# Six-block residual network with attention, cross-attention, routed experts and gated recurrence

A Trainium2 kernel in raw Bass, and a series of changes to it. Each change is traced through the code, then its result is given.

The kernel carries a residual `X` through six blocks, with each engine's queue written by hand in one `nc.Block()` and ordered only by semaphores. In the normalised blocks DVE normalises into `XN`, PE transposes it into `PS[0]` to `PS[3]`, ACT copies it to `XT`, PE multiplies by the weights, and DVE adds the result to `X`. Extra products listed in `SIDE` (keys, values, combined weights and one sum needed later) pass through `PS[6]` and `PS[7]` at named points, handed over by `side_mm` and `side_out`. Block 3 forms 24 products of `WA` in four pairs of PSUM banks; ACT reads two of every three and DVE the third, and `sig` and `iv_done` tell PE when a pair is free. The recurrence that follows is scanned by DVE, and PE multiplies its states by `WMIX` into all eight banks.

## The inputs

The reference program's inputs, by name, type and shape:

~~~text
x: float32 [8, 100, 256]
ctx_1024: float32 [8, 361, 256]
mask_BxS2_ik1: int32 [8, 361]
mask_BxS2_bk0: bool [8, 361]
L0_attn_Wq: float32 [256, 256]
L0_attn_bq: float32 [256]
L0_attn_Wk: float32 [256, 256]
L0_attn_bk: float32 [256]
L0_attn_Wv: float32 [256, 256]
L0_attn_bv: float32 [256]
L0_attn_Wo: float32 [256, 256]
L0_attn_bo: float32 [256]
L0_attn_pos_emb: float32 [1, 16, 250]
L0_xattn_Wq: float32 [256, 256]
L0_xattn_bq: float32 [256]
L0_xattn_Wk: float32 [256, 256]
L0_xattn_bk: float32 [256]
L0_xattn_Wv: float32 [256, 256]
L0_xattn_bv: float32 [256]
L0_ffn_Wr: float32 [256, 8]
L0_ffn_br: float32 [8]
L0_ffn_W1: float32 [8, 256, 256]
L0_ffn_b1: float32 [8, 256]
L0_ffn_W2: float32 [8, 256, 256]
L0_ffn_b2: float32 [8, 256]
L1_attn_W_aiv: float32 [256, 3072]
L1_attn_decay_bias: float32 [1024]
L1_attn_W_mix: float32 [1024, 256]
L1_attn_b_mix: float32 [256]
L1_xattn_Wq: float32 [256, 256]
L1_xattn_bq: float32 [256]
L1_xattn_Wk: float32 [256, 256]
L1_xattn_bk: float32 [256]
L1_xattn_Wv: float32 [256, 256]
L1_xattn_bv: float32 [256]
L1_xattn_Wo: float32 [256, 256]
L1_xattn_bo: float32 [256]
L1_ffn_weight: float32 [256, 256]
~~~

## The kernel

This version passes the check below. Parts that the changes do not touch are left out, as marked.

~~~python
from contextlib import ExitStack
import numpy as np
import concourse.bass as bass
from concourse import mybir
F32 = mybir.dt.float32
BF16 = mybir.dt.bfloat16
I32 = mybir.dt.int32
U32 = mybir.dt.uint32
U8 = mybir.dt.uint8
ALU = mybir.AluOpType
ACT = mybir.ActivationFunctionType
AX = mybir.AxisListType
B, T, D = 8, 100, 256
S = 361
H, DK = 16, 16
E = 8
N = B * T
CAP = N // E
P = 128
KT = D // P
HH = P // DK
G = 2
GB = B // G
GC = GB * T
EPS = 1e-5
MASKED = -1e30
REC = 1024
RT = REC // P
CHUNK = 64
TP = T + 1
FLOOR = 1e-10
NPOS = B + 1
SJ = [(0, 121), (121, 121), (242, 119)]
NJ = len(SJ)
PARTS = [(0, 0), (0, 1), (0, 2), (1, 0), (1, 1), (2, 0)]
ROW_MASK = len(PARTS) * DK
ROW_MAX = ROW_MASK + 1
KROWS = ROW_MAX + 3
HG = 4
VW = DK + 1
KSLOTS = 4
PSLOTS = 4
C_BQ0, C_BK0, C_BV0, C_BQX, C_BK1, C_BQ1, C_BV1, C_DEC, C_B1 = 0, 2, 4, 6, 8, 10, 12, 14, 22
NCB = C_B1 + 2 * E
R_BO0, R_BVX, R_BMIX, R_BO1 = range(4)
ROWBIAS = {0: R_BO0, 1: R_BVX, 3: R_BMIX, 4: R_BO1}
NBLOCKS = 6
def build(nc, a, out):
    ctx = ExitStack()
    with ctx:
        def sb(name, shape, dt=F32):
            return ctx.enter_context(nc.sbuf_tensor(name, shape, dt))
        def sem(name):
            return ctx.enter_context(nc.semaphore(name))
        def dram(name, shape, dt=F32):
            return nc.dram_tensor(name, shape, dt, kind="Internal").ap()
        PP = [ctx.enter_context(nc.psum_tensor(f"banks{i}", [P, 2, 512], F32)) for i in range(4)]
        PS = [PP[i // 2][:, i % 2] for i in range(8)]
        X = sb("X", [T, B, D])
        XN = sb("XN", [T, B, D])
        XT = sb("XT", [P, KT, N])
# ... lines 62 to 68 left out
        PICK = sb("PICK", [P, HG * VW])
# ... lines 70 to 73 left out
        CB = sb("CB", [P, NCB])
        RB = sb("RB", [T, 4, D])
        BR = sb("BR", [T, E])
# ... lines 77 to 79 left out
        DD = sb("DD", [P, B])
        CF = sb("CF", [P, NPOS])
        MW = 24 + HH + 24
        M = sb("M", [P, MW])
        PEM = sb("PEM", [P, NPOS, MW])
        SELT = sb("SELT", [P, B * KT, P])
        W0 = sb("W0", [P, 4, KT, D])
        WMIX = W0[:].rearrange("p a k d -> p (a k) d")
        WX = sb("WX", [P, 3, KT, D])
        WQK = sb("WQK", [P, KT, D])
        W4 = sb("W4", [P, 4, KT, D])
        WR = sb("WR", [P, KT, E])
        WF = sb("WF", [P, KT, D])
        WN = sb("WN", [P, KT, D])
# ... lines 94 to 101 left out
        CT = sb("CT", [P, KT, B * S])
        small = sb("small", [T, 14 * B * E])
        RA = sb("RA", [P, 8200])
        RBG = sb("RBG", [P, 2 * 3 * REC])
        RC = sb("RC", [P, 6500])
        RV = sb("RV", [P, B * NJ * H * VW])
# ... lines 108 to 121 left out
        KP = [part(RA, 5124 + 1083 * i, 3, KT, S, dt=BF16) for i in range(2)]
        PB = [part(RC, 800 * i, B, T) for i in range(5)]
        GA = part(RC, 4000, B, T)
        AC = part(RC, 4800, B, T)
        AL = part(RC, 5600, B, T)
        MX = part(RC, 6400, T)
        RS = part(RA, 7290, T)
        QKV = [part(RV, 1600 * i, KT, N) for i in range(3)]
        CN = part(RBG, 0, NJ, B, D)
        QK = part(RC, 0, KT, N)
        PX = [part(RC, 1600 + 364 * i, S) for i in range(2)]
        PT1 = [part(RC, 2400 + 300 * i, NJ, T) for i in range(2)]
        PC = part(RC, 3000, KT, N)
        W1 = part(RA, 0, E, KT, D)
        W2 = part(RA, 4096, E, KT, D)
        HT = [part(RC, 200 * i, KT, CAP) for i in range(2)]
        EO = part(RC, 400, E, D)
        B2 = part(RC, 2448, E, D)
        WA = part(RBG, 0, KT, 3 * REC)
        DEC = part(RA, 0, RT, B, TP)
        UU = part(RC, 0, RT, B, TP)
        CTF = CT[:].rearrange("p k s -> p (k s)")
        SQ = [part(CTF, 808 * i, B, TP) for i in range(4)]
        CD = part(CTF, 808 * 4, B, TP)
        BT = [part(CTF, 808 * (5 + i), B, TP) for i in range(2)]
        V4 = part(RV, 0, B * NJ, H, VW)
        KS = [part(r, H * S // 2 * i, H, S, dt=BF16) for r in (RA, RBG) for i in range(2)]
        QS = part(RC, 0, H, N, dt=BF16)
        P4 = [part(CTF, 1600 * i, H * T) for i in range(3)] + [
            part(SELT[:].rearrange("p a b -> p (a b)"), 0, H * T)]
        QW = part(CTF, 4800, KT, GC)
        QP = part(WX[:].rearrange("p a k d -> p (a k d)"), 0, 3, KT, GC, dt=BF16)
        NM = sb("NM", [T, 2, H])
        NP = sb("NP", [T, 2, 3, H], BF16)
        NT = [sb(f"NT{i}", [3 * H, T], BF16) for i in range(2)]
        ONT = PS[7][:, 0:KT * T].rearrange("p (k t) -> p k t", k=KT)
        Y4 = PS[7][:, KT * T:KT * T + D]
        NPT = PS[7][0:3 * H, 460:460 + T // 2].bitcast(BF16)
        OS = part(WQK[:].rearrange("p k d -> p (k d)"), 0, HG * T)
        RC4 = sb("RC4", [T, H])
        ON = zrow[:].rearrange("p (h d) -> p h d", h=H)
        OT = [part(PEM[:].rearrange("p n x -> p (n x)"), KT * T * i, KT, T) for i in range(2)]
        def tiny(i, n=B * E):
            return small[:, i * B * E:i * B * E + n]
        def tbe(i):
            return tiny(i).rearrange("p (b e) -> p b e", b=B)
        def tb(i):
            return tiny(i, B)
# ... lines 170 to 283 left out
            def __init__(self, eng, semaphore):
                self.eng, self.sem, self.n = eng, semaphore, 0
            def __call__(self, ins):
                self.n += 1
                ins.then_inc(self.sem, 1)
                self.eng.wait_ge(self.sem, self.n)
        SIDE = ([("qk", 0)] + [("k", b) for b in range(3)] + [("f", 0)] + [("k", b) for b in range(3, B)]
                + [("v", b) for b in range(B)])
        SIDE_AT = {"qkv": 1, "cope": 3, "cope2": 4, "ln1": 6, "b1_0": 7, "b1_1": 8, "b1_3": 9, "b1_5": 10,
                   "b1_7": 11, "ln2": 12, "router": 13, "route": 16, "gather": 18}
        def side_items(point, done):
            n = SIDE_AT.get(point, 0)
            items = list(range(done[0], n))
            done[0] = max(done[0], n)
            return items
        UNITS = [(s, k) for odd in range(2) for k in range(KT) for s in range(odd, B, 2)]
        POOL_UNITS = [u for u in range(len(UNITS)) if u % 4 == 3]
        DVE_UNITS = [u for u in range(len(UNITS)) if u % 4 != 3]
        PSLOT = {u: i % 3 for i, u in enumerate(DVE_UNITS)} | {u: 3 + i % 2 for i, u in enumerate(POOL_UNITS)}
        SUM_POOL = [u for u in range(2 * B) if u % 3 == 1]
        SUM_DVE = [u for u in range(2 * B) if u % 3 != 1]
        SSLOT = {u: i % 3 for i, u in enumerate(SUM_DVE)} | {u: 3 + i % 2 for i, u in enumerate(SUM_POOL)}
        PAIRS = H // 2
        UNITS4 = HG * NJ
        TICKS = 2 * PAIRS
        PLAN = ([("maxima", 2 * i, i) for i in range(PAIRS)]
# ... lines 310 to 314 left out
        PLAN_END = TICKS * (B - 1) + 60
        ORDER = ("parts", "sums_tr", "normalise", "out_tr", "out_mm", "maxima", "scores", "weighted",
                 "os_evac", "add")
        def run_block4(**own):
            for tick in range(PLAN_END):
                for name in ORDER:
                    for n, at, x in PLAN:
                        b = (tick - at) // TICKS
                        if n == name and name in own and (tick - at) % TICKS == 0 and 0 <= b < B:
                            own[name](b, x)
        def load_queries(queue, g, i):
            queue.wait_ge(q_st[g][i], 16)
            for r, (_, qp) in enumerate(PARTS):
                if qp == i:
                    queue.dma_start(QS[DK * r:DK * r + DK, :, GC * g:GC * g + GC],
                                    q_parts[qp, :, GC * g:GC * g + GC].rearrange("(h d) s -> d h s", d=DK)
                                    ).then_inc(qs_ld[g], 16)
        def load_maxima(queue, b, i):
            queue.dma_start(QS[ROW_MAX + i:ROW_MAX + i + 1, :, b * T:b * T + T],
                            NT[b % 2][H * i:H * i + H]).then_inc(nm_ld[i == 2][b % 2], 16)
        def aiv_pair(i):
            return (i + 2) % 4
        def y_before(L):
            return B * (L - (1 if L > 2 else 0))
        def sum_keys(dve, v, u, used, done_sem):
            dve.wait_ge(used, u + 1)
            v.tensor_reduce(O0[:, u % KT, (u // KT) * T:(u // KT) * T + T],
                            PB[SSLOT[u]].rearrange("p s t -> p t s"), AX.X, ALU.add).then_inc(done_sem, 1)
        block = ctx.enter_context(nc.Block())
        @block.sync
        def _(sp):
# ... lines 346 to 349 left out
            def weights(dst, names, s):
                for i, n in enumerate(names):
                    sp.dma_start(dst[:, i], a[n].rearrange("(k p) n -> p k n", p=P)).then_inc(s, 16)
# ... lines 353 to 385 left out
            sp.dma_start(W2, a["L0_ffn_W2"].rearrange("e (k p) n -> p e k n", p=P)).then_inc(ld["w2"], 16)
            sp.dma_start(WMIX, a["L1_attn_W_mix"].rearrange("(k p) n -> p k n", p=P)).then_inc(ld["wmix"], 16)
            sp.wait_ge(x_new, 2 * B)
            sp.dma_start(B2, a["L0_ffn_b2"].unsqueeze(0).broadcast_to([P, E, D])).then_inc(ld["b2"], 16)
            sp.dma_start(WA, a["L1_attn_W_aiv"].rearrange("(k p) n -> p k n", p=P)).then_inc(ld["wa"], 16)
            sp.wait_ge(scat, 16 * B)
            for g in range(G):
# ... lines 393 to 411 left out
            def zero_rows(rows, n):
                z = zeros_d.rearrange("a b -> (a b)").bitcast(BF16)[0:H * n]
                return z.rearrange("(o h n) -> o h n", o=1, h=H).broadcast_to([rows, H, n])
            def store_queries(g, i):
                sp.dma_start(q_parts[i, :, GC * g:GC * g + GC].rearrange("(k p) n -> p k n", p=P),
                             QP[:, i]).then_inc(q_st[g][i], 16)
            sp.wait_ge(zero_st, 32)
            sp.wait_ge(ones_st, 16)
            sp.wait_ge(mask_st, 16)
            sp.wait_ge(aiv_mm, 3 * RT)
            load_keys(2)
            load_keys(3)
            sp.wait_ge(state, RT)
            load_keys(0)
            load_keys(1)
            sp.wait_ge(y_mm, 3 * B)
            sp.dma_start(QS[ROW_MASK:ROW_MASK + 1].rearrange("p h n -> p (h n)"),
                         ones_d.rearrange("a b -> (a b)")[0:H * N].unsqueeze(0)).then_inc(qs_one, 16)
# ... lines 430 to 456 left out
        def _(pool):
            gp = nc.gpsimd
            link = Link(pool, pool_link)
            NQ = ALU.not_equal
# ... lines 461 to 474 left out
            def rsqrt(L):
                for g in range(G):
                    pool.wait_ge(var_ready, G * L + g + 1)
                    gp.tensor_tensor(rstd[:, GB * g:GB * g + GB], ve[:, GB * g:GB * g + GB], mhalf[:],
                                     ALU.pow).then_inc(rstd_ready, 1)
# ... lines 480 to 493 left out
            def bias(L):
                if L in ROWBIAS:
                    pool.wait_ge(xn_ready, B * L + B)
                    pool.wait_ge(ld["rows"], 32)
                    gp.tensor_tensor(X[:], X[:], RB[:, ROWBIAS[L]].unsqueeze(1).broadcast_to([T, B, D]),
                                     ALU.add).then_inc(bias_added, 1)
            def split_key(b):
                if b >= 2:
                    pool.wait_ge(k_st[b % 2], 16 * 3 * (b // 2))
                pool.wait_ge(side_out, SIDE.index(("k", b)) + 1)
                k32, parts = K32[b % 2], KP[b % 2]
                link(gp.tensor_tensor(k32, k32, parts[:, 0], ALU.subtract))
                link(gp.tensor_copy(parts[:, 1], k32))
                gp.tensor_tensor(parts[:, 2], k32, parts[:, 1], ALU.subtract).then_inc(k_split, 1)
# ... lines 508 to 554 left out
            for b in range(B):
                pool.wait_ge(xg_ready, b + 1)
                gp.indirect_dma_start(
                    slots_in, bass.IndirectOffsetOnAxis(ap=tb(11).bitcast(U32)[:, b:b + 1], axis=0),
                    XN[:, b, :], None, bounds_check=N - 1, oob_is_err=False).then_inc(scat, 16)
            pool.wait_ge(eo_st, 16 * E // 2)
            pool.wait_ge(xst_ready, 4)
# ... lines 562 to 566 left out
            rsqrt(3)
            pool.wait_ge(side_mm, len(SIDE))
            gp.memset(DEC[:, :, :, 0:1], 0.0)
            gp.memset(UU[:, :, :, 0:1], 0.0)
# ... lines 571 to 600 left out
        def _(act):
            sc = nc.scalar
            link = Link(act, act_link)
            done = [0]
            def xt_out(tr, first, ready, groups=range(G)):
                for g in groups:
                    act.wait_ge(tr, first + g + 1)
                    sc.activation(XT[:, :, GC * g:GC * g + GC], PP[g][:, :, 0:GC], ACT.Copy
                                  ).then_inc(ready, KT)
            def side(point):
                for i in side_items(point, done):
                    kind, b = SIDE[i]
                    act.wait_ge(side_mm, i + 1)
                    if kind == "qk":
                        act.wait_ge(ld["cb"], 16)
                        sc.activation(WQK[:].rearrange("p k d -> p (k d)"), PS[6][:], ACT.Copy)
                        sc.activation(BQ16[:], PS[7][:, 0:KT], ACT.Copy, scale=1 / 16)
                        sc.activation(BQ4[:], CB[:, C_BQ1:C_BQ1 + KT], ACT.Copy, scale=1 / 4
                                      ).then_inc(side_out, 1)
                    elif kind == "k":
                        if b >= 2:
                            act.wait_ge(k_split, b - 1)
                        if b >= 2:
                            act.wait_ge(k_st[b % 2], 16 * 3 * (b // 2))
                        for k in range(KT):
                            c = CB[:, C_BK1 + k:C_BK1 + k + 1]
                            sc.activation(K32[b % 2][:, k], PS[6 + k][:, 0:S], ACT.Identity, bias=c)
                            ins = sc.activation(KP[b % 2][:, 0, k], PS[6 + k][:, 0:S], ACT.Identity, bias=c)
                        ins.then_inc(side_out, 1)
                    elif kind == "f":
                        sc.activation(fs[:, 1:2], PS[7][:, 0:1], ACT.Copy).then_inc(side_out, 1)
                    else:
                        act.wait_ge(v_ones, 1)
                        d = V4[:, NJ * b:NJ * b + NJ, :, 0:DK]
                        n0, n2 = SJ[0][1], SJ[2][1]
                        sc.activation(d[0:n0, 0:2], PS[6][0:n0, :].rearrange("p (j h d) -> p j h d", j=2, h=H),
                                      ACT.Copy)
                        sc.activation(d[0:n2, 2], PS[7][0:n2, 0:D].rearrange("p (h d) -> p h d", h=H),
                                      ACT.Copy).then_inc(side_out, 1)
            xt_out(xn_tr, 0, xt_ready)
            act.wait_ge(ld["cb"], 16)
            for i in range(12):
                w, g, m = i // 4, i // 2 % 2, i % 2
                c = (C_BK0, C_BQ0, C_BV0)[w] + m
                act.wait_ge(qkv_mm, i + 1)
                sc.activation(QKV[w][:, m, GC * g:GC * g + GC], PS[4 + i % 2][:, 0:GC], ACT.Identity,
                              bias=CB[:, c:c + 1]).then_inc(qkv_out, 1)
            side("qkv")
            act.wait_ge(prod_used, len(UNITS))
            for g in range(G):
                ins = sc.activation(GA[:, GB * g:GB * g + GB], PS[g][:, 0:GC].rearrange("p (s t) -> p s t", s=GB),
                                    ACT.Sigmoid, scale=0.25)
            ins.then_inc(gates, 1)
            act.wait_ge(consts, 2)
            act.wait_ge(pos_ready, 1)
            at = 0
            for n in range(1, B):
                sc.activation(R0[:, at:at + (B - n) * T], GA[:, 0:B - n].rearrange("p s t -> p (s t)"),
                              ACT.Relu, bias=negn[:, n:n + 1]).then_inc(relus, 1)
                at += (B - n) * T
            side("cope")
            act.wait_ge(shifted, 1)
            sc.activation(AL, AL, ACT.Exp).then_inc(exp0, 1)
            side("cope2")
            xt_out(xn_tr, G, xt_ready, [0])
            side("ln1")
            xt_out(xn_tr, G, xt_ready, [1])
            for i in range(4):
                g, m = i // 2, i % 2
                act.wait_ge(qk_mm, i + 1)
                sc.activation(QK[:, m, GC * g:GC * g + GC], PS[4 + m][:, 0:GC], ACT.Identity,
                              bias=BQ16[:, m:m + 1], scale=1 / 16).then_inc(qk_out, 1)
            for i in range(B + 1):
# ... lines 674 to 679 left out
                if i >= 1:
# ... lines 681 to 683 left out
                        act.wait_ge(pc_mm, b - 1)
                    n0, n2 = SJ[0][1], SJ[2][1]
                    bank = PS[2][:, 0:NJ * T].rearrange("p (j t) -> p j t", j=NJ)
                    sc.activation(PT1[b % 2][0:n0, 0:2], bank[0:n0, 0:2], ACT.Copy).then_inc(pt_out, 1)
                    sc.activation(PT1[b % 2][0:n2, 2], bank[0:n2, 2], ACT.Copy).then_inc(pt_out, 1)
                side(f"b1_{i}")
            xt_out(xn_tr, 2 * G, xt_ready, [0])
            side("ln2")
            xt_out(xn_tr, 2 * G, xt_ready, [1])
            side("router")
            act.wait_ge(rt_shift, 1)
            sc.activation(tiny(3), tiny(2), ACT.Exp).then_inc(rt_exp, 1)
            side("route")
            xt_out(xs_tr, 0, xst_ready)
            for e in range(E):
                act.wait_ge(h_mm, e + 1)
# ... lines 700 to 705 left out
                ins.then_inc(h_out, 1)
            side("gather")
            xt_out(xn_tr, 3 * G, xt_ready)
            act.wait_ge(pads, 1)
            for j in range(RT):
                for w, dst in ((0, DEC), (1, UU)):
                    i = 3 * j + w
                    act.wait_ge(aiv_mm, i + 1)
                    for g in range(G):
                        src = PS[2 * aiv_pair(i) + g][:, 0:GC].rearrange("p (b t) -> p b t", b=GB)
                        o = dst[:, j, GB * g:GB * g + GB, 1:TP]
                        if w == 0:
                            ins = sc.activation(o, src, ACT.Sigmoid, bias=CB[:, C_DEC + j:C_DEC + j + 1])
                        else:
                            ins = sc.activation(o, src, ACT.Sigmoid)
                    ins.then_inc(sig, 1)
                if j % 4 == 3:
# ... lines 723 to 726 left out
            for i in range(4):
                g, m = i // 2, i % 2
                if m == 0:
                    xt_out(xn_tr, 4 * G, xt_ready, [g])
                act.wait_ge(q4_mm, i + 1)
                if i == 2:
# ... lines 733 to 735 left out
                    act.wait_ge(q_st[0][2], 16)
                sc.activation(QW[:, m], PS[4 + m][:, 0:GC], ACT.Identity, bias=BQ4[:, m:m + 1], scale=1 / 4)
                sc.activation(QP[:, 0, m], PS[4 + m][:, 0:GC], ACT.Identity, bias=BQ4[:, m:m + 1],
                              scale=1 / 4).then_inc(q4_out, 1)
            def exps(b, u):
# ... lines 741 to 749 left out
            def parts_out(b, _):
                act.wait_ge(np_tr, b + 1)
                if b >= 2:
                    act.wait_ge(nm_ld[0][b % 2], 16 * 2 * (b // 2))
                    act.wait_ge(nm_ld[1][b % 2], 16 * (b // 2))
                sc.activation(NT[b % 2][:], NPT, ACT.Copy).then_inc(np_out, 1)
            def os_evac(b, _):
                act.wait_ge(pv_mm, UNITS4 * (b + 1))
                if b >= 1:
                    act.wait_ge(os_tr, b)
                sc.activation(OS, PS[6][:, 0:HG * T], ACT.Copy).then_inc(os_out, 1)
            def ot_evac(b, _):
                act.wait_ge(on_tr, b + 1)
                if b >= 2:
                    act.wait_ge(y_mm, y_before(4) + b - 1)
                for k in range(KT):
                    c = C_BV1 + k
                    ins = sc.activation(OT[b % 2][:, k], ONT[:, k], ACT.Identity, bias=CB[:, c:c + 1])
                ins.then_inc(ot_out, 1)
# ... lines 769 to 771 left out
        def _(pe):
            mm = nc.tensor.matmul
            done = [0]
            def transposes(first, g, tr=xn_tr):
                for j in range(GB):
                    b = GB * g + j
                    if first is not None:
                        pe.wait_ge(xn_ready, first + b + 1)
                    for k in range(KT):
                        ins = nc.tensor.transpose(PS[2 * g + k][:, j * T:j * T + T],
                                                  XN[:, b, k * P:(k + 1) * P], identf[0:T, 0:T])
                ins.then_inc(tr, 1)
            def project(r, lhs, rhs, bank):
                if bank is None:
                    bank = PS[4 + r % 2]
                    if r >= 2:
                        pe.wait_ge(x_new, r - 1)
                for k in range(KT):
                    ins = mm(bank[0:T, 0:D], lhs(k), rhs(k), start=(k == 0), stop=(k == KT - 1))
                ins.then_inc(y_mm, 1)
            def side(point):
                for i in side_items(point, done):
                    kind, b = SIDE[i]
                    if i >= 1:
                        pe.wait_ge(side_out, i)
                    if kind == "qk":
                        pe.wait_ge(ld["wx"], 48)
                        pe.wait_ge(ld["cb"], 16)
                        for m in range(KT):
                            for k in range(KT):
                                mm(PS[6][:, m * D:(m + 1) * D], WX[:, 0, k, m * P:(m + 1) * P], WX[:, 1, k, :],
                                   start=(k == 0), stop=(k == KT - 1))
                        for m in range(KT):
                            for k in range(KT):
                                ins = mm(PS[7][:, m:m + 1], WX[:, 1, k, m * P:(m + 1) * P],
                                         CB[:, C_BQX + k:C_BQX + k + 1], start=(k == 0), stop=(k == KT - 1))
                    elif kind == "k":
                        pe.wait_ge(ld["w4"], 64)
                        pe.wait_ge(ld["ct"], 32)
                        for m in range(KT):
                            for k in range(KT):
                                ins = mm(PS[6 + m][:, 0:S], W4[:, 0, k, m * P:(m + 1) * P],
                                         CT[:, k, b * S:(b + 1) * S], start=(k == 0), stop=(k == KT - 1))
                    elif kind == "f":
                        pe.wait_ge(asum, 1)
                        pe.wait_ge(x_new, B)
                        ins = mm(PS[7][:, 0:1], onesf[:], fs[:, 3:4], start=True, stop=True)
                    else:
                        if b == 0:
                            pe.wait_ge(v_ones, 1)
                        for j, (s0, n) in enumerate(SJ):
                            o = PS[6][0:n, j * D:(j + 1) * D] if j < 2 else PS[7][0:n, 0:D]
                            for k in range(KT):
                                ins = mm(o, CT[:, k, b * S + s0:b * S + s0 + n], W4[:, 1, k, :],
                                         start=(k == 0), stop=(k == KT - 1))
                    ins.then_inc(side_mm, 1)
# ... lines 828 to 831 left out
            for i in range(12):
                w, g, m = i // 4, i // 2 % 2, i % 2
                pe.wait_ge(xt_ready, KT * (g + 1))
                if i >= 2:
                    pe.wait_ge(qkv_out, i - 1)
                for k in range(KT):
                    ins = mm(PS[4 + i % 2][:, 0:GC], W0[:, w, k, m * P:(m + 1) * P], XT[:, k, GC * g:GC * g + GC],
                             start=(k == 0), stop=(k == KT - 1))
                ins.then_inc(qkv_mm, 1)
            pe.wait_ge(consts, 3)
            pe.wait_ge(qkv_out, 8)
            pe.wait_ge(xt_ready, KT * G)
            for n in range(NPOS):
                bank, c0 = (PS[2], n * T) if n < 5 else (PS[3], (n - 5) * T)
                for odd in range(2):
                    for k in range(KT):
                        x0 = 24 - (16 * odd + HH * k)
                        for c in range(4):
                            s = 2 * c + odd
                            ins = mm(bank[32 * c:32 * c + 32, c0:c0 + T], PEM[:, n, x0:x0 + 32],
                                     QKV[1][:, k, s * T:s * T + T], start=(odd == 0 and k == 0),
                                     stop=(odd == 1 and k == 1))
            ins.then_inc(cope_mm, 1)
            side("qkv")
            nd = npl = 0
            for u, (s, k) in enumerate(UNITS):
                odd, c = s % 2, s // 2
                if u in POOL_UNITS:
                    npl += 1
                    pe.wait_ge(prod_pool, npl)
# ... lines 862 to 864 left out
                x0 = 24 - (16 * odd + HH * k)
                for g in range(G):
                    ins = mm(PS[g][32 * c:32 * c + 32, 0:GC], M[:, x0:x0 + 32],
                             PB[PSLOT[u]][:, GB * g:GB * g + GB].rearrange("p s t -> p (s t)"),
                             start=(odd == 0 and k == 0), stop=(odd == 1 and k == 1))
                ins.then_inc(prod_used, 1)
            side("cope")
            side("cope2")
            def project0(b):
                units = range(KT * b + KT)
                pe.wait_ge(sum_dve, sum(u in SUM_DVE for u in units))
                if any(u in SUM_POOL for u in units):
                    pe.wait_ge(sum_pool, sum(u in SUM_POOL for u in units))
                if b >= 2:
                    pe.wait_ge(x_new, b - 1)
                project(b, lambda k: O0[:, k, b * T:b * T + T], lambda k: W0[:, 3, k, :], PS[6 + b % 2])
            pe.wait_ge(probs0, 1)
            pe.wait_ge(consts, 4)
            pe.wait_ge(qkv_out, 12)
            pe.wait_ge(side_out, SIDE_AT["cope2"])
            for u in range(KT * B):
                if u >= 3:
                    pe.wait_ge(spread_used, u - 2)
                for g in range(G):
                    ins = mm(PS[2 * (u % 3) + g][:, 0:GC], SELT[:, u],
                             AL[:, GB * g:GB * g + GB].rearrange("p s t -> p (s t)"), start=True, stop=True)
                ins.then_inc(spread_mm, 1)
                if u >= 5 and u % 2:
                    project0((u - 5) // 2)
            project0(B - 2)
            project0(B - 1)
            pe.wait_ge(spread_used, KT * B)
            transposes(B, 0)
            side("ln1")
            transposes(B, 1)
            for i in range(4):
                g, m = i // 2, i % 2
                pe.wait_ge(xt_ready, KT * G + KT * (g + 1))
                if i >= 2:
                    pe.wait_ge(qk_out, i - 1)
                for k in range(KT):
                    ins = mm(PS[4 + m][:, 0:GC], WQK[:, k, m * P:(m + 1) * P], XT[:, k, GC * g:GC * g + GC],
                             start=(k == 0), stop=(k == KT - 1))
                ins.then_inc(qk_mm, 1)
# ... lines 909 to 912 left out
            for i in range(B + 3):
                if i < B:
# ... lines 915 to 918 left out
                    for k in range(KT):
                        mm(o, QK[:, k, b * T:b * T + T], CT[:, k, b * S:(b + 1) * S], start=(k == 0), stop=False)
                    mm(o, selb[:, b, :], mkx[:], start=False, stop=True).then_inc(sc_mm, 1)
                if 1 <= i <= B:
                    b = i - 1
# ... lines 924 to 930 left out
                if 2 <= i <= B + 1:
# ... lines 932 to 935 left out
                    for m in range(KT):
                        for j, (s0, n) in enumerate(SJ):
                            ins = mm(PS[3][:, m * T:m * T + T], CN[0:n, j, b, m * P:(m + 1) * P],
                                     PT1[b % 2][0:n, j], start=(j == 0), stop=(j == NJ - 1))
                    ins.then_inc(pc_mm, 1)
                if i >= 3:
                    b = i - 3
                    pe.wait_ge(pc_out, b + 1)
                    project(B + b, lambda k: PC[:, k, b * T:b * T + T], lambda k: WX[:, 2, k, :], None)
                side(f"b1_{i}")
            transposes(2 * B, 0)
            side("ln2")
            transposes(2 * B, 1)
            pe.wait_ge(x_new, 2 * B)
            pe.wait_ge(ld["wr"], 16)
            for b in range(B):
                pe.wait_ge(xt_ready, 2 * KT * G + KT * (b // GB + 1))
                for k in range(KT):
                    ins = mm(PS[4][0:T, b * E:(b + 1) * E], XT[:, k, b * T:b * T + T], WR[:, k, :],
                             start=(k == 0), stop=(k == KT - 1))
            ins.then_inc(rt_mm, 1)
            side("router")
            pe.wait_ge(onehot, 1)
            oh = tiny(9).bitcast(BF16)
            mm(PS[5][0:T, 0:B * E], tri[:], oh[:, 0:B * E], start=True, stop=False)
            mm(PS[5][0:T, 0:B * E], onesb[0:T, 0:T], oh[:, B * E:2 * B * E], start=False, stop=True
               ).then_inc(pos_mm, 1)
            side("route")
            for g in range(G):
                pe.wait_ge(xs_ld[g], 16)
# ... lines 966 to 969 left out
            pe.wait_ge(xg_ready, B)
            pe.wait_ge(side_out, SIDE_AT["route"])
            for i in range(E + 1):
                if i < E:
# ... lines 974 to 976 left out
                    for m in range(KT):
                        for k in range(KT):
                            ins = mm(PS[4 + e % 2][:, m * CAP:(m + 1) * CAP], W1[:, e, k, m * P:(m + 1) * P],
                                     XT[:, k, e * CAP:(e + 1) * CAP], start=(k == 0), stop=(k == KT - 1))
                    ins.then_inc(h_mm, 1)
                if i >= 1:
# ... lines 983 to 986 left out
                    for k in range(KT):
                        ins = mm(PS[6 + e % 2][0:CAP, 0:D], HT[e % 2][:, k], W2[:, e, k, :],
                                 start=(k == 0), stop=(k == KT - 1))
                    ins.then_inc(eo_mm, 1)
            pe.wait_ge(eo_out, E)
            side("gather")
            def aiv(i, g):
                j, w = i // 3, i % 3
                for k in range(KT):
                    c = w * REC + j * P
                    ins = mm(PS[2 * aiv_pair(i) + g][:, 0:GC], WA[:, k, c:c + P], XT[:, k, GC * g:GC * g + GC],
                             start=(k == 0), stop=(k == KT - 1))
                return ins
            transposes(3 * B, 0)
            pe.wait_ge(side_out, len(SIDE))
            pe.wait_ge(ld["wa"], 16)
            pe.wait_ge(xt_ready, 3 * KT * G + KT)
            for i in range(2):
                aiv(i, 0)
            transposes(3 * B, 1)
            pe.wait_ge(xt_ready, 4 * KT * G)
            for i in range(3 * RT):
                if i >= 4:
                    jp, wp = (i - 4) // 3, (i - 4) % 3
                    if wp < 2:
                        pe.wait_ge(sig, 2 * jp + wp + 1)
                    else:
                        pe.wait_ge(iv_done, jp + 1)
                if i >= 2:
                    aiv(i, 0)
                aiv(i, 1).then_inc(aiv_mm, 1)
            pe.wait_ge(iv_done, RT)
            pe.wait_ge(sig, 2 * RT)
            pe.wait_ge(ld["wmix"], 16)
            for j in range(RT // 2):
                pe.wait_ge(state, j + 1)
                for b in range(B):
                    mm(PS[b][0:T, 0:D], UU[:, j, b, 1:TP], WMIX[:, j, :], start=(j == 0), stop=False)
            for b in range(B):
                for j in range(RT // 2, RT):
                    pe.wait_ge(state, j + 1)
                    ins = mm(PS[b][0:T, 0:D], UU[:, j, b, 1:TP], WMIX[:, j, :], start=False,
                             stop=(j == RT - 1))
                ins.then_inc(y_mm, 1)
            pe.wait_ge(x_new, 3 * B + 6)
            for i in range(4):
                g, m = i // 2, i % 2
                if m == 0:
                    transposes(4 * B, g)
                pe.wait_ge(xt_ready, 4 * KT * G + KT * (g + 1))
                if i >= 2:
                    pe.wait_ge(q4_out, i - 1)
                for k in range(KT):
                    ins = mm(PS[4 + m][:, 0:GC], W4[:, 2, k, m * P:(m + 1) * P], XT[:, k, GC * g:GC * g + GC],
                             start=(k == 0), stop=(k == KT - 1))
                ins.then_inc(q4_mm, 1)
# ... lines 1043 to 1046 left out
            pe.wait_ge(ks_zero, 16 * KSLOTS)
            pe.wait_ge(xt_ready, 5 * KT * G)
            def maxima(b, i):
                if i == 0:
# ... lines 1051 to 1060 left out
            def parts_tr(b, _):
                pe.wait_ge(np_ready, b + 1)
                if b >= 1:
                    pe.wait_ge(np_out, b)
                if b >= 2:
                    pe.wait_ge(on_ready, b - 1)
                nc.tensor.transpose(NPT, NP[:, b % 2].rearrange("p i h -> p (i h)"), identb[0:T, 0:T]
                                    ).then_inc(np_tr, 1)
# ... lines 1069 to 1105 left out
            def out_tr(b, _):
                pe.wait_ge(on_ready, b + 1)
                pe.wait_ge(np_out, min(B, b + 3))
                for k in range(KT):
                    ins = nc.tensor.transpose(ONT[:, k], zrow[:][:, k * P:(k + 1) * P], identf[0:T, 0:T])
                ins.then_inc(on_tr, 1)
            def out_mm(b, _):
                pe.wait_ge(ot_out, b + 1)
                project(4 * B + b, lambda k: OT[b % 2][:, k], lambda k: W4[:, 3, k, :], Y4)
# ... lines 1115 to 1117 left out
            for b in range(B):
                if b % GB == 0:
                    transposes(5 * B, b // GB)
                    pe.wait_ge(xt_ready, 5 * KT * G + KT * (b // GB + 1))
                if b >= 3:
                    pe.wait_ge(x_new, 5 * B + b - 3)
                project(5 * B + b, lambda k: XT[:, k, b * T:b * T + T], lambda k: WN[:, k, :], PS[4 + b % 4])
        @block.vector
        def _(dve):
            v = nc.vector
            link = Link(dve, dve_link)
            def stats(L, b):
                if L == 0:
                    dve.wait_ge(ld_x[b // GB], 16)
                else:
                    dve.wait_ge(x_new, B * (L - 1) + b + 1)
                v.bn_stats(st6[:, b], X[:, b]).then_inc(stats_done, 1)
            def aggregate(L, b):
                dve.wait_ge(stats_done, B * L + b + 1)
                v.bn_aggr(mv[:, b], st6[:, b]).then_inc(aggregated, 1)
            def variance(L, g):
                sl = slice(GB * g, GB * g + GB)
                dve.wait_ge(aggregated, B * L + GB * (g + 1))
                v.tensor_scalar(ve[:, sl], mv[:, sl, 1], EPS, None, ALU.add).then_inc(var_ready, 1)
            def norm(L, g):
                dve.wait_ge(rstd_ready, G * L + g + 1)
                for b in range(GB * g, GB * g + GB):
                    v.tensor_scalar(XN[:, b], X[:, b], mv[:, b, 0:1], rstd[:, b:b + 1], ALU.subtract, ALU.mult
                                    ).then_inc(xn_ready, 1)
# ... lines 1147 to 1163 left out
            def add(L, b, bank):
                dve.wait_ge(y_mm, y_before(L) + b + 1)
                if b == 0:
                    dve.wait_ge(bias_added, sum(l in ROWBIAS for l in range(L + 1)))
                v.tensor_tensor(X[:, b], X[:, b], bank[0:T, 0:D], ALU.add).then_inc(x_new, 1)
                after(L, b)
# ... lines 1170 to 1195 left out
            dve.wait_ge(pos_ready, 1)
            dve.wait_ge(cope_mm, 1)
            def coef(n, keys):
                bank, c0 = (PS[2], n * T) if n < 5 else (PS[3], (n - 5) * T)
                return bank[:, c0:c0 + T].unsqueeze(1).broadcast_to([P, keys, T])
# ... lines 1201 to 1210 left out
            for n, r in ramps:
                link(v.tensor_tensor(AC[:, 0:B - n], AC[:, 0:B - n], r, ALU.add))
            dve.wait_ge(prod_used, len(UNITS))
            for g in range(G):
                ins = v.scalar_tensor_tensor(
# ... lines 1216 to 1247 left out
            for i in range(B + 3):
# ... lines 1249 to 1262 left out
                if i >= 3:
                    b = i - 3
                    dve.wait_ge(y_mm, B + b + 1)
                    dve.wait_ge(pc_out, b + 1)
                    v.scalar_tensor_tensor(out=X[:, b], in0=PS[4 + b % 2][0:T, 0:D], scalar=tb(4)[:, b:b + 1],
                                           in1=X[:, b], op0=ALU.mult, op1=ALU.add).then_inc(x_new, 1)
                    after(1, b)
            RL, DF, EX, OH, VM = tbe(5), tbe(2), tbe(3), tbe(6), tbe(7)
# ... lines 1271 to 1290 left out
            GATE, POS, KEEP, SL = tb(1), tb(4), tb(10), tb(13)
# ... lines 1292 to 1316 left out
            def flat(t):
                return t.rearrange("p b t -> p (b t)")
            def inputs(j):
                dve.wait_ge(roots, j + 1)
                v.scalar_tensor_tensor(out=flat(UU[:, j]), in0=flat(SQ[j % 4]), scalar=1e-4, in1=flat(UU[:, j]),
                                       op0=ALU.max, op1=ALU.mult).then_inc(u_done, 1)
                dve.wait_ge(u_done, j + 1)
                v.tensor_tensor_scan(flat(UU[:, j]), flat(DEC[:, j]), flat(UU[:, j]), 0.0, ALU.mult, ALU.add
                                     ).then_inc(state, 1)
            dve.wait_ge(pads, 1)
            for j in range(RT):
                a_t = DEC[:, j, :, 1:TP]
                bt = BT[j % 2]
                dve.wait_ge(sig, 2 * j + 1)
# ... lines 1331 to 1335 left out
                v.tensor_tensor_scan(flat(CD), flat(DEC[:, j]), flat(bt), 0.0, ALU.mult, ALU.max
                                     ).then_inc(cdec, 1)
                dve.wait_ge(sig, 2 * j + 2)
                dve.wait_ge(aiv_mm, 3 * j + 3)
                for g in range(G):
                    o = UU[:, j, GB * g:GB * g + GB, 1:TP]
                    src = PS[2 * aiv_pair(3 * j + 2) + g][:, 0:GC].rearrange("p (b t) -> p b t", b=GB)
                    ins = v.tensor_tensor(o, o, src, ALU.mult)
                ins.then_inc(iv_done, 1)
                dve.wait_ge(iv_done, j + 1)
                dve.wait_ge(cdec, j + 1)
                link(v.scalar_tensor_tensor(out=flat(UU[:, j]), in0=flat(CD), scalar=1.0, in1=flat(UU[:, j]),
                                            op0=ALU.min, op1=ALU.mult))
                if j >= 4:
                    inputs(j - 4)
                if j == 1:
                    dve.wait_ge(side_out, SIDE.index(("f", 0)) + 1)
                    link(v.tensor_scalar(fs[:, 1:2], fs[:, 1:2], 1.0 / (D * D), EPS, ALU.mult, ALU.max))
                    v.tensor_scalar(fs[:, 0:1], fs[:, 1:2], 0.5, None, ALU.mult)
# ... lines 1355 to 1357 left out
                    v.tensor_tensor(WN[:], WN[:], WF[:], ALU.subtract).then_inc(wf_ready, 1)
            for j in range(RT - 4, RT):
                inputs(j)
            for b in range(B):
# ... lines 1362 to 1369 left out
            def row_max(b, i):
                w = PAIRS * b + i
                dve.wait_ge(mx_mm, w + 1)
                if i == 0 and b >= 2:
                    dve.wait_ge(np_ready, b - 1)
                v.tensor_reduce(NM[:, b % 2, 2 * i:2 * i + 2], PP[w % 2][0:T, :, 0:S], AX.X, ALU.max, negate=True
                                ).then_inc(mx_out, 1)
            def normalise(b, _):
                dve.wait_ge(os_tr, b + 1)
                if b >= 1:
                    dve.wait_ge(on_tr, b)
                o = PS[7][0:T, 0:H * VW].rearrange("p (h w) -> p h w", h=H)
                link(v.reciprocal(RC4[:], o[:, :, DK]))
                v.tensor_tensor(ON, o[:, :, 0:DK], RC4[:].unsqueeze(2).broadcast_to([T, H, DK]), ALU.mult
                                ).then_inc(on_ready, 1)
# ... lines 1385 to 1387 left out
_OUT = (B, T, D)
def kernel(**inputs):
# ... lines 1390 to 1393 left out
    def cols(v):
        return v.reshape(-1, P).T
# ... lines 1396 to 1413 left out
    for n, v in laid.items():
        v = np.ascontiguousarray(v)
        arrays["in_" + n] = v
        aps[n] = nc.dram_tensor("in_" + n, v.shape, mybir.dt.from_np(v.dtype), kind="ExternalInput").ap()
    out = nc.dram_tensor("out_x", _OUT, F32, kind="ExternalOutput").ap()
# ... lines 1419 to 1422 left out
~~~

## The check

Each version is built for the chip and then run in the instruction-level simulator with its race detector on. The run must end, and the outputs must be finite and agree with the reference within bounds. A version can fail by a data race (a PSUM bank conflict among them), a semaphore race, a deadlock, NaN or inf, wrong values, a read of memory that it has not written, or a refusal by the build. The simulator fills memory that was never written with NaN and refuses most reads of bytes that still belong to an earlier tile.

## Change 1, to the kernel above

~~~diff
--- before.py
+++ after.py
@@ -1012,9 +1012,12 @@
                         pe.wait_ge(sig, 2 * jp + wp + 1)
                     else:
                         pe.wait_ge(iv_done, jp + 1)
-                if i >= 2:
-                    aiv(i, 0)
-                aiv(i, 1).then_inc(aiv_mm, 1)
+                for g in range(G):
+                    for k in range(KT):
+                        c = w * REC + j * P
+                        ins = mm(PS[2 * (i % 4) + g][:, 0:GC], WA[:, k, c:c + P], XT[:, k, GC * g:GC * g + GC],
+                                 start=(k == 0), stop=(k == KT - 1))
+                ins.then_inc(aiv_mm, 1)
             pe.wait_ge(iv_done, RT)
             pe.wait_ge(sig, 2 * RT)
             pe.wait_ge(ld["wmix"], 16)
~~~

The change replaces the `aiv` calls in PE's `3 * RT` loop with matmuls written in place that name their `PS` pair by `i % 4`. Two things are to be checked: whether `j` and `w` in column `c` of `WA` belong to the current `i`, and whether each product lands in the `PS` pair that its ACT or DVE reader takes through `aiv_pair`.

In `aiv`, `j, w = i // 3, i % 3` binds names local to that function. The loop body that now computes `c = w * REC + j * P` assigns `jp` and `wp`, never `j` or `w`. Both keep one value through all 24 trips; the last printed bindings leave 2 and 2. Every product of the loop then uses the same column block of `WA`, a fault in the values.

The readers use `(i + 2) % 4`. For `i = 0` ACT waits for `aiv_mm` 1 and reads `PS[4]`. PE's trip 0 wrote `PS[0]` and `PS[1]`, and its trip 2 writes `PS[4]`. The waits on `sig` and `iv_done` stand under `if i >= 4`, so PE goes from trip 0 into trip 2 without waiting for ACT.

ACT's read and PE's write share one bank on all partitions with nothing between them, which the Trainium skill ("PSUM — Partial Sum Buffer") states is a collision. This race is met at the first sigmoid, before any output can be compared.

Verdict: it fails with a data race.

Result: the version failed with a data race.

~~~text
PsumBankConflict: PSUM bank conflict (core 0): Activation READ(banks2) and the earlier PE WRITE(banks2) both use PSUM bank 4, partitions 0-31, and nothing orders them: the earlier instruction is PE instruction #616 and engine Activation is only synchronized with PE instructions through #611. Two engines may not access one 2048-byte PSUM bank within the same 32-partition quadrant at the same time, reads included and whether or not their bytes overlap (here partitions 0-127 on PE and 0-127 on Activation): the bank is one single-ported RAM per partition and the hardware does not arbitrate. On trn2 the NEFF runs to completion and NRT reports TRAINIUM_NC_ERROR_TYPE_PSUM_COLLISION (NRT_EXEC_COMPLETED_WITH_ERR, code 1004), a colliding read can return corrupted data and a colliding Activation or DVE write is mostly dropped; measured for every pairing of a PE write, an Activation read or write and a DVE read or write in one block, clean across quadrants and across banks. Order the two with a semaphore wait, or put them on different banks. (neuron-cc's scheduler fences such pairs, in a pass concourse does not run; Tile serializes the accesses to each PSUM bank.)
[cut]
~~~

## Change 2, to the kernel above

~~~diff
--- before.py
+++ after.py
@@ -290,7 +290,8 @@
         SIDE = ([("qk", 0)] + [("k", b) for b in range(3)] + [("f", 0)] + [("k", b) for b in range(3, B)]
                 + [("v", b) for b in range(B)])
         SIDE_AT = {"qkv": 1, "cope": 3, "cope2": 4, "ln1": 6, "b1_0": 7, "b1_1": 8, "b1_3": 9, "b1_5": 10,
-                   "b1_7": 11, "ln2": 12, "router": 13, "route": 16, "gather": 18}
+                   "b1_7": 11,
+                   "ln2": 13, "route": 15, "gather": 18}
         def side_items(point, done):
             n = SIDE_AT.get(point, 0)
             items = list(range(done[0], n))
@@ -332,8 +333,6 @@
         def load_maxima(queue, b, i):
             queue.dma_start(QS[ROW_MAX + i:ROW_MAX + i + 1, :, b * T:b * T + T],
                             NT[b % 2][H * i:H * i + H]).then_inc(nm_ld[i == 2][b % 2], 16)
-        def aiv_pair(i):
-            return (i + 2) % 4
         def y_before(L):
             return B * (L - (1 if L > 2 else 0))
         def sum_keys(dve, v, u, used, done_sem):
@@ -662,9 +661,8 @@
             act.wait_ge(shifted, 1)
             sc.activation(AL, AL, ACT.Exp).then_inc(exp0, 1)
             side("cope2")
-            xt_out(xn_tr, G, xt_ready, [0])
+            xt_out(xn_tr, G, xt_ready)
             side("ln1")
-            xt_out(xn_tr, G, xt_ready, [1])
             for i in range(4):
                 g, m = i // 2, i % 2
                 act.wait_ge(qk_mm, i + 1)
@@ -687,10 +685,8 @@
                     sc.activation(PT1[b % 2][0:n0, 0:2], bank[0:n0, 0:2], ACT.Copy).then_inc(pt_out, 1)
                     sc.activation(PT1[b % 2][0:n2, 2], bank[0:n2, 2], ACT.Copy).then_inc(pt_out, 1)
                 side(f"b1_{i}")
-            xt_out(xn_tr, 2 * G, xt_ready, [0])
+            xt_out(xn_tr, 2 * G, xt_ready)
             side("ln2")
-            xt_out(xn_tr, 2 * G, xt_ready, [1])
-            side("router")
             act.wait_ge(rt_shift, 1)
             sc.activation(tiny(3), tiny(2), ACT.Exp).then_inc(rt_exp, 1)
             side("route")
@@ -712,7 +708,7 @@
                     i = 3 * j + w
                     act.wait_ge(aiv_mm, i + 1)
                     for g in range(G):
-                        src = PS[2 * aiv_pair(i) + g][:, 0:GC].rearrange("p (b t) -> p b t", b=GB)
+                        src = PS[2 * (i % 4) + g][:, 0:GC].rearrange("p (b t) -> p b t", b=GB)
                         o = dst[:, j, GB * g:GB * g + GB, 1:TP]
                         if w == 0:
                             ins = sc.activation(o, src, ACT.Sigmoid, bias=CB[:, C_DEC + j:C_DEC + j + 1])
@@ -895,8 +891,8 @@
             project0(B - 1)
             pe.wait_ge(spread_used, KT * B)
             transposes(B, 0)
+            transposes(B, 1)
             side("ln1")
-            transposes(B, 1)
             for i in range(4):
                 g, m = i // 2, i % 2
                 pe.wait_ge(xt_ready, KT * G + KT * (g + 1))
@@ -944,8 +940,8 @@
                     project(B + b, lambda k: PC[:, k, b * T:b * T + T], lambda k: WX[:, 2, k, :], None)
                 side(f"b1_{i}")
             transposes(2 * B, 0)
+            transposes(2 * B, 1)
             side("ln2")
-            transposes(2 * B, 1)
             pe.wait_ge(x_new, 2 * B)
             pe.wait_ge(ld["wr"], 16)
             for b in range(B):
@@ -954,7 +950,6 @@
                     ins = mm(PS[4][0:T, b * E:(b + 1) * E], XT[:, k, b * T:b * T + T], WR[:, k, :],
                              start=(k == 0), stop=(k == KT - 1))
             ins.then_inc(rt_mm, 1)
-            side("router")
             pe.wait_ge(onehot, 1)
             oh = tiny(9).bitcast(BF16)
             mm(PS[5][0:T, 0:B * E], tri[:], oh[:, 0:B * E], start=True, stop=False)
@@ -990,44 +985,35 @@
                     ins.then_inc(eo_mm, 1)
             pe.wait_ge(eo_out, E)
             side("gather")
-            def aiv(i, g):
+            transposes(3 * B, 0)
+            transposes(3 * B, 1)
+            pe.wait_ge(side_out, len(SIDE))
+            pe.wait_ge(xt_ready, 4 * KT * G)
+            pe.wait_ge(ld["wa"], 16)
+            for i in range(3 * RT):
                 j, w = i // 3, i % 3
-                for k in range(KT):
-                    c = w * REC + j * P
-                    ins = mm(PS[2 * aiv_pair(i) + g][:, 0:GC], WA[:, k, c:c + P], XT[:, k, GC * g:GC * g + GC],
-                             start=(k == 0), stop=(k == KT - 1))
-                return ins
-            transposes(3 * B, 0)
-            pe.wait_ge(side_out, len(SIDE))
-            pe.wait_ge(ld["wa"], 16)
-            pe.wait_ge(xt_ready, 3 * KT * G + KT)
-            for i in range(2):
-                aiv(i, 0)
-            transposes(3 * B, 1)
-            pe.wait_ge(xt_ready, 4 * KT * G)
-            for i in range(3 * RT):
                 if i >= 4:
                     jp, wp = (i - 4) // 3, (i - 4) % 3
                     if wp < 2:
                         pe.wait_ge(sig, 2 * jp + wp + 1)
                     else:
                         pe.wait_ge(iv_done, jp + 1)
-                if i >= 2:
-                    aiv(i, 0)
-                aiv(i, 1).then_inc(aiv_mm, 1)
+                for g in range(G):
+                    for k in range(KT):
+                        c = w * REC + j * P
+                        ins = mm(PS[2 * (i % 4) + g][:, 0:GC], WA[:, k, c:c + P], XT[:, k, GC * g:GC * g + GC],
+                                 start=(k == 0), stop=(k == KT - 1))
+                ins.then_inc(aiv_mm, 1)
             pe.wait_ge(iv_done, RT)
             pe.wait_ge(sig, 2 * RT)
             pe.wait_ge(ld["wmix"], 16)
-            for j in range(RT // 2):
+            for j in range(RT):
                 pe.wait_ge(state, j + 1)
                 for b in range(B):
-                    mm(PS[b][0:T, 0:D], UU[:, j, b, 1:TP], WMIX[:, j, :], start=(j == 0), stop=False)
-            for b in range(B):
-                for j in range(RT // 2, RT):
-                    pe.wait_ge(state, j + 1)
-                    ins = mm(PS[b][0:T, 0:D], UU[:, j, b, 1:TP], WMIX[:, j, :], start=False,
+                    ins = mm(PS[b][0:T, 0:D], UU[:, j, b, 1:TP], WMIX[:, j, :], start=(j == 0),
                              stop=(j == RT - 1))
-                ins.then_inc(y_mm, 1)
+                    if j == RT - 1:
+                        ins.then_inc(y_mm, 1)
             pe.wait_ge(x_new, 3 * B + 6)
             for i in range(4):
                 g, m = i // 2, i % 2
@@ -1339,7 +1325,7 @@
                 dve.wait_ge(aiv_mm, 3 * j + 3)
                 for g in range(G):
                     o = UU[:, j, GB * g:GB * g + GB, 1:TP]
-                    src = PS[2 * aiv_pair(3 * j + 2) + g][:, 0:GC].rearrange("p (b t) -> p b t", b=GB)
+                    src = PS[2 * ((3 * j + 2) % 4) + g][:, 0:GC].rearrange("p (b t) -> p b t", b=GB)
                     ins = v.tensor_tensor(o, o, src, ALU.mult)
                 ins.then_inc(iv_done, 1)
                 dve.wait_ge(iv_done, j + 1)
~~~

The change reschedules the side work, issues both transpose groups together, numbers the `aiv_mm` bank pairs by `i % 4`, and runs the `WMIX` product in one loop. Two things are to be checked: whether PE and ACT take the same `SIDE` items in order with `PS[6]` and `PS[7]` free, and whether PE, ACT and DVE name the same `PS` pair for each `i`.

`SIDE` has 18 items. PE and ACT both drop `router`; items 11 and 12 fall to `ln2`, 13 and 14 to `route`, 15 to 17 to `gather`, on both engines. PE waits for `side_out` `i` before item `i`, and ACT for `side_mm` `i + 1`, so `PS[6]` and `PS[7]` hold one item at a time. Expert sums enter them after `SIDE_AT["route"]`, now 15, and `gather` follows `eo_out` 8. At `ln1` and `ln2` both engines finish both transpose groups before the side items.

PE and ACT name pair `i % 4`, and DVE `(3 * j + 2) % 4` where `i` is `3 * j + 2`. From trip 4 PE waits for the reader of product `i - 4`, the same pair. Before trip 0, `xt_ready` 16 shows `PS[0]` to `PS[3]` copied out.

In the `WMIX` loop each `PS[b]` opens at `j == 0` and increments `y_mm` on its last matmul; the Trainium skill ("TensorE: Matmul & The Clock Gate") has matmuls complete in program order.

Verdict: it passes the check.

Result: the version passed the check.

## Change 3, on top of change 2

~~~diff
--- before.py
+++ after.py
@@ -333,6 +333,8 @@
         def load_maxima(queue, b, i):
             queue.dma_start(QS[ROW_MAX + i:ROW_MAX + i + 1, :, b * T:b * T + T],
                             NT[b % 2][H * i:H * i + H]).then_inc(nm_ld[i == 2][b % 2], 16)
+        def aiv_pair(i):
+            return (i + 2) % 4
         def y_before(L):
             return B * (L - (1 if L > 2 else 0))
         def sum_keys(dve, v, u, used, done_sem):
@@ -644,7 +646,6 @@
                 act.wait_ge(qkv_mm, i + 1)
                 sc.activation(QKV[w][:, m, GC * g:GC * g + GC], PS[4 + i % 2][:, 0:GC], ACT.Identity,
                               bias=CB[:, c:c + 1]).then_inc(qkv_out, 1)
-            side("qkv")
             act.wait_ge(prod_used, len(UNITS))
             for g in range(G):
                 ins = sc.activation(GA[:, GB * g:GB * g + GB], PS[g][:, 0:GC].rearrange("p (s t) -> p s t", s=GB),
@@ -661,8 +662,9 @@
             act.wait_ge(shifted, 1)
             sc.activation(AL, AL, ACT.Exp).then_inc(exp0, 1)
             side("cope2")
-            xt_out(xn_tr, G, xt_ready)
+            xt_out(xn_tr, G, xt_ready, [0])
             side("ln1")
+            xt_out(xn_tr, G, xt_ready, [1])
             for i in range(4):
                 g, m = i // 2, i % 2
                 act.wait_ge(qk_mm, i + 1)
@@ -685,8 +687,10 @@
                     sc.activation(PT1[b % 2][0:n0, 0:2], bank[0:n0, 0:2], ACT.Copy).then_inc(pt_out, 1)
                     sc.activation(PT1[b % 2][0:n2, 2], bank[0:n2, 2], ACT.Copy).then_inc(pt_out, 1)
                 side(f"b1_{i}")
-            xt_out(xn_tr, 2 * G, xt_ready)
+            xt_out(xn_tr, 2 * G, xt_ready, [0])
             side("ln2")
+            xt_out(xn_tr, 2 * G, xt_ready, [1])
+            side("router")
             act.wait_ge(rt_shift, 1)
             sc.activation(tiny(3), tiny(2), ACT.Exp).then_inc(rt_exp, 1)
             side("route")
@@ -708,7 +712,7 @@
                     i = 3 * j + w
                     act.wait_ge(aiv_mm, i + 1)
                     for g in range(G):
-                        src = PS[2 * (i % 4) + g][:, 0:GC].rearrange("p (b t) -> p b t", b=GB)
+                        src = PS[2 * aiv_pair(i) + g][:, 0:GC].rearrange("p (b t) -> p b t", b=GB)
                         o = dst[:, j, GB * g:GB * g + GB, 1:TP]
                         if w == 0:
                             ins = sc.activation(o, src, ACT.Sigmoid, bias=CB[:, C_DEC + j:C_DEC + j + 1])
@@ -837,7 +841,7 @@
             pe.wait_ge(consts, 3)
             pe.wait_ge(qkv_out, 8)
             pe.wait_ge(xt_ready, KT * G)
-            for n in range(NPOS):
+            def cope(n):
                 bank, c0 = (PS[2], n * T) if n < 5 else (PS[3], (n - 5) * T)
                 for odd in range(2):
                     for k in range(KT):
@@ -847,8 +851,7 @@
                             ins = mm(bank[32 * c:32 * c + 32, c0:c0 + T], PEM[:, n, x0:x0 + 32],
                                      QKV[1][:, k, s * T:s * T + T], start=(odd == 0 and k == 0),
                                      stop=(odd == 1 and k == 1))
-            ins.then_inc(cope_mm, 1)
-            side("qkv")
+                ins.then_inc(cope_mm, 1)
             nd = npl = 0
             for u, (s, k) in enumerate(UNITS):
                 odd, c = s % 2, s // 2
@@ -864,6 +867,9 @@
                              PB[PSLOT[u]][:, GB * g:GB * g + GB].rearrange("p s t -> p (s t)"),
                              start=(odd == 0 and k == 0), stop=(odd == 1 and k == 1))
                 ins.then_inc(prod_used, 1)
+                if u % 2 == 0:
+                    cope(u // 2)
+            cope(NPOS - 1)
             side("cope")
             side("cope2")
             def project0(b):
@@ -891,8 +897,8 @@
             project0(B - 1)
             pe.wait_ge(spread_used, KT * B)
             transposes(B, 0)
+            side("ln1")
             transposes(B, 1)
-            side("ln1")
             for i in range(4):
                 g, m = i // 2, i % 2
                 pe.wait_ge(xt_ready, KT * G + KT * (g + 1))
@@ -940,8 +946,8 @@
                     project(B + b, lambda k: PC[:, k, b * T:b * T + T], lambda k: WX[:, 2, k, :], None)
                 side(f"b1_{i}")
             transposes(2 * B, 0)
+            side("ln2")
             transposes(2 * B, 1)
-            side("ln2")
             pe.wait_ge(x_new, 2 * B)
             pe.wait_ge(ld["wr"], 16)
             for b in range(B):
@@ -950,6 +956,7 @@
                     ins = mm(PS[4][0:T, b * E:(b + 1) * E], XT[:, k, b * T:b * T + T], WR[:, k, :],
                              start=(k == 0), stop=(k == KT - 1))
             ins.then_inc(rt_mm, 1)
+            side("router")
             pe.wait_ge(onehot, 1)
             oh = tiny(9).bitcast(BF16)
             mm(PS[5][0:T, 0:B * E], tri[:], oh[:, 0:B * E], start=True, stop=False)
@@ -985,13 +992,22 @@
                     ins.then_inc(eo_mm, 1)
             pe.wait_ge(eo_out, E)
             side("gather")
+            def aiv(i, g):
+                j, w = i // 3, i % 3
+                for k in range(KT):
+                    c = w * REC + j * P
+                    ins = mm(PS[2 * aiv_pair(i) + g][:, 0:GC], WA[:, k, c:c + P], XT[:, k, GC * g:GC * g + GC],
+                             start=(k == 0), stop=(k == KT - 1))
+                return ins
             transposes(3 * B, 0)
+            pe.wait_ge(side_out, len(SIDE))
+            pe.wait_ge(ld["wa"], 16)
+            pe.wait_ge(xt_ready, 3 * KT * G + KT)
+            for i in range(2):
+                aiv(i, 0)
             transposes(3 * B, 1)
-            pe.wait_ge(side_out, len(SIDE))
             pe.wait_ge(xt_ready, 4 * KT * G)
-            pe.wait_ge(ld["wa"], 16)
             for i in range(3 * RT):
-                j, w = i // 3, i % 3
                 if i >= 4:
                     jp, wp = (i - 4) // 3, (i - 4) % 3
                     if wp < 2:
~~~

The change interleaves `cope` with the unit products, moves side work, and brings back `aiv_pair` and a split first transpose. Two things are to be checked: whether every `PS[2]` and `PS[3]` value read through `coef` is complete under DVE's wait on `cope_mm`, and whether the `3 * RT` loop's `j`, `w` and `PS` pair match what ACT and DVE read for each `i`.

`coef` reads `PS[2]` for `n < 5` and `PS[3]` from `n` 5 up. Its guard is `dve.wait_ge(cope_mm, 1)`. In the version it starts from, one increment followed all nine positions; now `cope` adds one per position, so count 1 covers `cope(0)` alone.

There are 16 units, and `cope(u // 2)` follows each even one, so `cope(0)` to `cope(7)` precede unit 15 and `cope(NPOS - 1)` follows it. ACT's `relus` increments come after its wait for `prod_used` 16, which unit 15 raises. An order taken through them reaches `cope(7)` and stops there. The 16 matmuls of `cope(8)` write `PS[3]` in all four quadrants, unordered with DVE's reads of `PS[3]`. Where the columns differ, the bank is still the same.

The `3 * RT` loop has lost `j, w = i // 3, i % 3` and writes pair `i % 4`, which DVE matches, while ACT reads `(i + 2) % 4`. That second fault lies in block 3, so the race of block 0 is met first.

Verdict: it fails with a data race.

Result: the version failed with a data race.

~~~text
PsumBankConflict: PSUM bank conflict (core 0): DVE READ(banks1) and the earlier PE WRITE(banks1) both use PSUM bank 3, partitions 0-31, and nothing orders them: the earlier instruction is PE instruction #213 and engine DVE is only synchronized with PE instructions through #200. Two engines may not access one 2048-byte PSUM bank within the same 32-partition quadrant at the same time, reads included and whether or not their bytes overlap (here partitions 0-31 on PE and 0-127 on DVE): the bank is one single-ported RAM per partition and the hardware does not arbitrate. On trn2 the NEFF runs to completion and NRT reports TRAINIUM_NC_ERROR_TYPE_PSUM_COLLISION (NRT_EXEC_COMPLETED_WITH_ERR, code 1004), a colliding read can return corrupted data and a colliding Activation or DVE write is mostly dropped; measured for every pairing of a PE write, an Activation read or write and a DVE read or write in one block, clean across quadrants and across banks. Order the two with a semaphore wait, or put them on different banks. (neuron-cc's scheduler fences such pairs, in a pass concourse does not run; Tile serializes the accesses to each PSUM bank.)
[cut]
~~~
